# A change to a kernel

A Trainium2 kernel in raw Bass. Each change is traced through the code before it is run; then its result is given, and at the end why.

## The inputs

The reference program's inputs, by name, type and shape:

~~~text
L0_attn_hidden_states: float32 [8, 256, 256]
L0_attn_Wq: float32 [192, 256]
L0_attn_Wk: float32 [192, 256]
L0_attn_Wv: float32 [384, 256]
L0_attn_Wb: float32 [6, 256]
L0_attn_Wa: float32 [6, 256]
L0_attn_A_log: float32 [6]
L0_attn_dt_bias: float32 [6]
L0_attn_conv_wq: float32 [192, 4]
L0_attn_conv_wk: float32 [192, 4]
L0_attn_conv_wv: float32 [384, 4]
L0_attn_Wg: float32 [384, 256]
L0_attn_norm_w: float32 [64]
L0_attn_Wo: float32 [256, 384]
L0_ffn_weight: float32 [256, 256]
L0_ffn_rram_variation: float32 [256, 256]
~~~

## The kernel

This version passes the check below. Parts that the changes do not touch are left out, as marked.

~~~python
from contextlib import ExitStack
import concourse.bass as bass
from concourse import mybir
ALU = mybir.AluOpType
ACT = mybir.ActivationFunctionType
AX = mybir.AxisListType
F32 = mybir.dt.float32
I32 = mybir.dt.int32
BF16 = mybir.dt.bfloat16
P = 128
B, T, HID = 8, 256, 256
H, DK, DV, TAPS = 6, 32, 64, 4
CH = 32
NC = T // CH
PAIRS = B // 2
G3 = 3
U = G3 * NC
TOK = 2 * T
TT = TOK // P
KT = HID // P
CONV_TILES, GATE_TILES = 6, 3
VTILE_LO, VTILE_HI, VTILE_B = 3, 4, 5
HALF = CH // 2
CONV_DEPTH = 4
SLOT = [(j + CONV_DEPTH - 1) % CONV_DEPTH for j in range(CONV_TILES)]
UH = U // 2
EPS_K = 1e-6
EPS_O = 1e-5 * DK
EPS_LN = 1e-5
TH_X, TH_W, SC_W = 0.33, 0.2, 0.6
RSQRT_MAGIC = 0x5F3759DF
C_QUARTER, C_REP, C_TRI, C_STRICT, C_ONES, C_IDENT = 0, 4, 132, 260, 388, 516
C_UPPER, C_ROWA, C_ROWB, C_LESS_B, C_END = 644, 676, 677, 678, 679
class OwnResults:
    def __init__(self, eng, sem):
        self.eng, self.sem, self.n = eng, sem, 0
    def counted(self, instruction):
        self.n += 1
        instruction.then_inc(self.sem, 1)
        return self.n
    def until(self, n):
        self.eng.wait_ge(self.sem, n)
    def __call__(self, instruction):
        self.until(self.counted(instruction))
def program(nc, x, x_t, w_proj, w_conv, w_ab, a_log, dt_bias, norm_w, w_out, w_ffn, w_rram, consts, out):
    ctx = ExitStack()
    with ctx:
        def sb(name, shape, dt=F32):
            return ctx.enter_context(nc.sbuf_tensor(name, shape, dt))
        def pb(name, shape, dt=F32):
            return ctx.enter_context(nc.psum_tensor(name, shape, dt))
        def sem(name):
            return ctx.enter_context(nc.semaphore(name))
        def view(flat, start, *sizes, dt=F32):
            n = 1
            for size in sizes:
                n *= size
            words = n if dt == F32 else n // 2
            v = flat[:, start:start + words]
            if dt != F32:
                v = v.bitcast(dt)
            names = "abcde"[:len(sizes)]
            return v.rearrange(f"p ({' '.join(names)}) -> p {' '.join(names)}",
                               **dict(zip(names[1:], sizes[1:])))
        cst = sb("cst", [P, C_END])
# ... lines 66 to 71 left out
        nw = sb("nw", [P, GATE_TILES])
# ... lines 73 to 81 left out
        sub_buf = sb("sub_buf", [P, U * CH])
# ... lines 83 to 107 left out
        kc_tok = view(chunk_buf, 0, U, DK)
        qe_tok = view(sub_buf, 0, U, DK)
        kg_tok = sb("kg_tok", [P, 2, U, DK])
        kc_ch = sb("kc_ch", [P, 2, U, CH])
        qe_ch = sb("qe_ch", [P, 2, U, CH])
        gm = sb("gm", [P, U, CH])
        dexp = gm
        dt_m = sb("dt_m", [P, U, CH])
        x_m = view(chunk_buf, 0, U, CH)
        a_t = sb("a_t", [P, 2, U, CH])
        l16 = sb("l16", [P, HALF, CH])
        x12 = sb("x12", [P, U, CH])
        inv16 = sb("inv16", [P, HALF + 1, CH + 1])
        x16 = sb("x16", [P, CH, HALF])
        x16_t = sb("x16_t", [P, CH, HALF])
        prod16 = view(sub_buf, 0, (HALF // 2) * HALF)
        t_t = sb("t_t", [P, U, CH])
        p_sb = sb("p_sb", [P, U, CH])
        decay = sb("decay", [P, G3, NC])
        eps_o = sb("eps_o", [P, G3, NC])
        r_sb = sb("r_sb", [P, G3, DV])
        u_sb = sb("u_sb", [P, G3, DV])
        s_sb = sb("s_sb", [P, G3, DV])
        s_dec = sb("s_dec", [P, G3, DV])
        o_all = sb("o_all", [P, G3, NC, DV])
        o_sq = view(x1_buf, 0, U, DV)
        gate = view(gate_buf, 0, GATE_TILES, TOK)
        m_o = sb("m_o", [P, U])
        v_all = sb("v_all", [P, U + TT])
        r_all = sb("r_all", [P, U + TT])
        t_all = sb("t_all", [P, U + TT])
        (v_o, v_n), (r_o, r_n), (t_o, t_n) = ((t[:, 0:U], t[:, U:]) for t in (v_all, r_all, t_all))
        o_ch = view(conv_buf, 0, GATE_TILES, TOK)
# ... lines 141 to 149 left out
        UF = U // 2
# ... lines 151 to 154 left out
        end_x1 = kq[:, :, :, :].rearrange("p g k t -> p (g k t)")[:, 0:TT * HID].rearrange(
            "p (b s c) -> p b s c", b=2, s=2)
        end_pos = view(tok_buf, 0, 2, 2, HID, dt=BF16)
        end_xq = view(tok_buf, TT * HID // 2, 2, 2, HID, dt=BF16)
        end_xq_t = view(tok_buf, TT * HID, 2, 2 * KT * P, dt=BF16)
        pj = pb("pj", [P, 2, 512])
        fr = pb("fr", [P, 3, 512])
        pc = pb("pc", [P, 512])
        po = pb("po", [P, 512])
        pg = pb("pg", [P, 512])
        y_bank = (pg, pj[:, 1, :])
        turn_bank = (fr[:, 2, :], pj[:, 0, :])
        ld_const, ld_conv, ld_x0, ld_x, ld_wproj, ld_wrest, ld_small, ld_wout, ld_res, hid_moved = (
            sem(n) for n in ("ld_const", "ld_conv", "ld_x0", "ld_x", "ld_wproj", "ld_wrest", "ld_small",
                             "ld_wout", "ld_res", "hid_moved"))
        zeroed, vec_own, act_own, ffn_ready = (sem(n) for n in ("zeroed", "vec_own", "act_own", "ffn_ready"))
        proj_done, tile_out, silu_done, kc_part, on_scaled = (
            sem(n) for n in ("proj_done", "tile_out", "silu_done", "kc_part", "on_scaled"))
        conv_done = [sem(f"conv_done{j}") for j in range(CONV_TILES)]
        ab_done, abt_abs, soft_done, alog_exp, rep_in, rep_done, g_in, beta_in, cum_done, par_done = (
            sem(n) for n in ("ab_done", "abt_abs", "soft_done", "alog_exp", "rep_in",
                             "rep_done", "g_in", "beta_in", "cum_done", "par_done"))
        kq_tok_done, sq_done, park_done, gm_done, dexp_mm, dexp_done, dt_done, c2_done = (
            sem(n) for n in ("kq_tok_done", "sq_done", "park_done", "gm_done", "dexp_mm", "dexp_done",
                             "dt_done", "c2_done"))
        v_tok_done, kc_done, qe_done, kg_done, ga_mm, at_done, x_done, x12_done = (
            sem(n) for n in ("v_tok_done", "kc_done", "qe_done", "kg_done", "ga_mm", "at_done",
                             "x_done", "x12_done"))
        x16_done, p_mm, p_done, merge_mm, tt_done, decay_in = (
            sem(n) for n in ("x16_done", "p_mm", "p_done", "merge_mm", "tt_done", "decay_in"))
        ks_mm, r_done, u_mm, u_done, s_mm, s_done, sdec_done, o_mm, o_out = (
            sem(n) for n in ("ks_mm", "r_done", "u_mm", "u_done", "s_mm", "s_done", "sdec_done", "o_mm",
                             "o_out"))
        gate_mm, gate_done = (sem(n) for n in ("gate_mm", "gate_done"))
        osq_done, on_done, og_done, y_mm, y_in, xq_done, xqt_mm, xqt_done, ffn_mm, ffn_in, out_done = (
            sem(n) for n in ("osq_done", "on_done", "og_done", "y_mm", "y_in", "xq_done", "xqt_mm",
                             "xqt_done", "ffn_mm", "ffn_in", "out_done"))
        end_x, end_squared, end_gated, end_y, end_ternary = (
            sem(n) for n in ("end_x", "end_squared", "end_gated", "end_y", "end_ternary"))
        end_turned, end_moved, end_ffn, end_out, end_stored = (
            sem(n) for n in ("end_turned", "end_moved", "end_ffn", "end_out", "end_stored"))
        N_SMALL = 4
        block = ctx.enter_context(nc.Block())
        def after(eng, semaphore, count, k, per_pair):
            eng.wait_ge(semaphore, k * per_pair + count)
        def spread(kind, n):
            moves = []
            for q in range(4):
                rows = slice(32 * q, 32 * q + 32)
                src = fr[rows, 1 + n, 0:n_tiles // 2 * 8 * H].rearrange(
                    "p (k b n h c) -> p k b n h c", k=2, b=2, n=2, c=4)
# ... lines 206 to 210 left out
            return moves
        def first(k):
            return k == 0
        def last(k):
            return k == PAIRS - 1
        @block.sync
        def _(sp):
            sp.dma_start(wproj[:, :, 0:P], w_proj.rearrange("k p n -> p k n")[:, :, 0:P]).then_inc(ld_wproj, 16)
            sp.dma_start(xt[:, :, 0:TOK], x_t.rearrange("k p n -> p k n")[:, :, 0:TOK]).then_inc(ld_x0, 16)
            sp.dma_start(wproj[:, :, P:], w_proj.rearrange("k p n -> p k n")[:, :, P:]).then_inc(ld_wrest, 16)
            sp.dma_start(wab[:, :, :], w_ab.rearrange("k p n -> p k n")).then_inc(ld_small, 16)
            sp.dma_start(nw[:, :], norm_w).then_inc(ld_small, 16)
            sp.dma_start(alog[:, :], a_log.to_broadcast([P, H])).then_inc(ld_small, 16)
            sp.dma_start(dtb[:, :], dt_bias.to_broadcast([P, H])).then_inc(ld_small, 16)
            sp.dma_start(xt[:, :, TOK:], x_t.rearrange("k p n -> p k n")[:, :, TOK:]).then_inc(ld_x, 16)
            sp.dma_start(wf[:, :, :], w_ffn.rearrange("k p n -> p k n")).then_inc(hid_moved, 16)
            sp.dma_start(wr[:, :, :], w_rram.rearrange("k p n -> p k n")).then_inc(hid_moved, 16)
            sp.dma_start(wout[:, :, :], w_out.rearrange("k p n -> p k n")).then_inc(ld_wout, 16)
            x_pairs = x.rearrange("(q b) t c -> q (b t) c", b=2)
            out_pairs = out.rearrange("(q b) t c -> q (b t) c", b=2)
            def load_residual(k):
                after(sp, on_scaled, 1, k, 1)
                sp.dma_start(res[:, :, :], x_pairs[k, :, :].rearrange(
                    "(n p) c -> p n c", p=P)).then_inc(ld_res, 16)
            def store(k):
                for n in range(2):
                    after(sp, out_done, n + 1, k, 2)
                    sp.dma_start(out_pairs[k, n * T:(n + 1) * T, :].rearrange(
                        "(n p) c -> p n c", p=P), y_out[:, 2 * n:2 * n + 2, :]).then_inc(hid_moved, 16)
            load_residual(0)
            for k in range(1, PAIRS - 1):
                load_residual(k)
                store(k - 1)
            sp.wait_ge(tt_done, PAIRS)
            sp.dma_start(end_x1.rearrange("p b s c -> p (b s) c"), x_pairs[PAIRS - 1, :, :].rearrange(
                "(n p) c -> p n c", p=P)).then_inc(end_x, 16)
            out_last = out_pairs[PAIRS - 1, :, :].rearrange("(b s p) c -> p b s c", b=2, s=2)
            store(PAIRS - 2)
            for s in range(2):
                sp.wait_ge(end_out, 2 * (s + 1))
                sp.dma_start(out_last[:, :, s, :], end_hid[:, :, s, :]).then_inc(end_stored, 16)
            sp.wait_ge(hid_moved, 16 * 2 * PAIRS)
            sp.wait_ge(end_stored, 32)
        @block.tensor
        def _(pe):
            def by_head(out, stationary, moving, **flags):
                for h in range(4):
                    rows = slice(32 * h, 32 * h + 32)
                    mm = pe.matmul(out[rows], stationary[rows], moving[rows], **flags)
                return mm
            def project(k, j):
                if not first(k):
                    if j < 2:
                        after(pe, dexp_done, 0, k, 1)
                    if j == 1:
                        after(pe, y_in, 0, k - 1, 2)
                if not (first(k) and j < 2):
                    after(pe, tile_out, j - 1, k, CONV_TILES)
                for t in range(KT):
                    mm = pe.matmul(pj[:, j % 2, :], wproj[:, t, j * P:(j + 1) * P],
                                   xt[:, t, k * TOK:(k + 1) * TOK], start=(t == 0), stop=(t == KT - 1))
                mm.then_inc(proj_done, 1)
            def gates(k, j):
                if not first(k) or j > 0:
# ... lines 275 to 300 left out
            def merge(k):
                after(pe, x12_done, 1, k, 1)
                after(pe, x16_done, 1, k, 2)
                after(pe, at_done, 1, k, 1)
                for u in range(U):
                    mm = by_head(fr[:, 0, u * HALF:(u + 1) * HALF], x12[:, u, :], x16_t[:, u, :],
                                 start=True, stop=True)
                mm.then_inc(p_mm, 1)
            def merge_second(k):
                after(pe, x16_done, 2, k, 2)
                after(pe, p_done, 1, k, 1)
                for u in range(U):
                    mm = by_head(fr[:, 2, u * HALF:(u + 1) * HALF], p_sb[:, u, :], x16[:, u, :],
                                 start=True, stop=True)
                mm.then_inc(merge_mm, 1)
# ... lines 316 to 340 left out
            def to_state(k, c):
# ... lines 342 to 344 left out
                if c < NC - 1:
                    for g in range(G3):
                        mm = by_head(pc[:, g * DV:(g + 1) * DV], kg_tok[:, k % 2, g * NC + c, :], u_sb[:, g, :],
                                     start=True, stop=True)
                    mm.then_inc(s_mm, 1)
                if c == 0 and not first(k):
                    after(pe, o_out, 0, k, NC)
                for g in range(G3):
                    mm = by_head(po[:, g * DV:(g + 1) * DV], a_t[:, k % 2, g * NC + c, :], u_sb[:, g, :],
                                 start=(c == 0 and g == 0), stop=True, skip_group_check=True)
                mm.then_inc(o_mm, 1)
            def project_out(k, part):
                if part == 0:
                    after(pe, og_done, GATE_TILES, k, GATE_TILES)
                for n in range(2 * part, 2 * part + 2):
                    for j in range(GATE_TILES):
                        mm = pe.matmul(y_bank[part][:, (n % 2) * HID:(n % 2 + 1) * HID],
                                       o_ch[:, j, n * P:(n + 1) * P], wout[:, j, :],
                                       start=(j == 0), stop=(j == GATE_TILES - 1))
                    if n % 2:
                        mm.then_inc(y_mm, 1)
            def feed_forward(k):
                after(pe, xq_done, 1, k, 1)
                after(pe, gate_done, GATE_TILES, k, GATE_TILES)
                for n in range(TT):
                    for t in range(KT):
                        mm = pe.transpose(pg[:, :].bitcast(BF16)[:, (n * KT + t) * P:(n * KT + t + 1) * P],
                                          xq[:, n, t * P:(t + 1) * P], identb[:, :])
                mm.then_inc(xqt_mm, 1)
            def feed_forward_products(k, part):
                if part == 0:
# ... lines 376 to 378 left out
                for n in range(2 * part, 2 * part + 2):
# ... lines 380 to 384 left out
                    if n % 2:
                        mm.then_inc(ffn_mm, 1)
            def end_project_out(s):
                pe.wait_ge(end_gated, GATE_TILES * (s + 1))
                for b in range(2):
                    for j in range(GATE_TILES):
# ... lines 391 to 401 left out
            def end_feed_forward(s):
                pe.wait_ge(end_moved, s + 1)
                for b in range(2):
                    for t in range(KT):
                        for w in range(3):
                            mm = pe.matmul(fr[:, s, b * HID:(b + 1) * HID],
                                           end_xq_t[:, s, (b * KT + t) * P:(b * KT + t + 1) * P],
                                           wsplit[:, w, t, :], start=(t == 0 and w == 0),
                                           stop=(t == KT - 1 and w == 2))
                mm.then_inc(end_ffn, 1)
            def turn(k, front, tail):
                if front and not first(k):
                    project(k + 1, 0)
                if tail:
                    project_out(k - 1, 0)
                merge_second(k)
                if tail:
                    project_out(k - 1, 1)
                for c in range(NC):
                    from_state(k, c)
                    if front and c == 1:
                        project(k + 1, 3)
                    if tail and c == 2:
                        feed_forward_products(k - 1, 0)
                    if front and 6 <= c < 8:
                        gates(k, c - 5)
                    solve(k, c)
                    if front and c == 0:
                        project(k + 1, 1)
                    if tail and c == 1:
                        feed_forward(k - 1)
                    if front and c == 1:
                        project(k + 1, 4)
                    if tail and c == 2:
                        feed_forward_products(k - 1, 1)
                    if front and c == 2:
                        project(k + 1, 5)
                    if front and c == 3:
                        exponents(k + 1)
                    if front and c == 4:
                        chunk_products(k + 1, 0)
                    to_state(k, c)
                    if front and c == 4:
                        chunk_products(k + 1, 1)
                    if front and c == 5:
                        chunk_products(k + 1, 2)
                    if front and c == 5:
                        gates(k, 0)
                    if not front and 2 <= c < 5:
                        gates(k, c - 2)
                    if front and c == 0:
                        project(k + 1, 2)
                if front:
                    merge(k + 1)
            pe.wait_ge(ld_wproj, 16)
            pe.wait_ge(ld_x0, 16)
            project(0, 0)
            pe.wait_ge(ld_wrest, 16)
            for j in range(1, CONV_TILES):
                project(0, j)
            pe.wait_ge(ld_x, 16)
            pe.wait_ge(ld_small, 16 * N_SMALL)
            for n in range(B * T // P):
                for t in range(KT):
                    mm = pe.matmul(fr[:, 0, n * 2 * H:(n + 1) * 2 * H], xt[:, t, n * P:(n + 1) * P],
                                   wab[:, t, :], start=(t == 0), stop=(t == KT - 1))
            mm.then_inc(ab_done, 1)
# ... lines 469 to 501 left out
        def _(act):
            act.dma_start(wconv[:, :, :], w_conv.rearrange("j p m -> p j m")).then_inc(ld_conv, 16)
            act.dma_start(cst[:, :], consts).then_inc(ld_const, 16)
            def tile_out_of_psum(k, j):
                after(act, proj_done, j + 1, k, CONV_TILES)
                if not first(k) or j >= CONV_DEPTH:
                    after(act, silu_done, j + 1 - CONV_DEPTH if j >= CONV_DEPTH else 0, k, CONV_TILES)
                if not first(k) and j == 1:
                    after(act, y_mm, 0, k - 1, 2)
                bank = pj[:, j % 2, :].rearrange("p (b t) -> p b t", b=2)
                act.activation(raw[:, SLOT[j], :, TAPS - 1:], bank, ACT.Copy)
                act.activation(conv[:, SLOT[j], :, :], bank, ACT.Identity,
                               scale=wconv[:, j, TAPS - 1:TAPS]).then_inc(tile_out, 1)
            def silu(k, j):
                after(act, conv_done[j], 1, k, 1)
# ... lines 517 to 523 left out
                A, N = slice(0, 64), slice(64, P)
# ... lines 525 to 534 left out
                }[j]
                for rows, b, dst in moves:
                    src = slice(0, 2) if b is None else b
                    e = act.activation(dst, conv[rows, SLOT[j], src, :], ACT.Silu)
                e.then_inc(silu_done, 1)
            def exp_d(k):
                after(act, dexp_mm, 1, k, 1)
                for n in range(2):
                    e = act.activation(dexp[:, n * UH:(n + 1) * UH, :].rearrange("p u t -> p (u t)"),
                                       pj[:, n, 0:UH * CH], ACT.Exp)
                e.then_inc(dexp_done, 1)
            def square(k):
                after(act, kq_tok_done, 1, k, 1)
                if not first(k):
                    after(act, og_done, 0, k - 1, GATE_TILES)
                act.activation(sq_tok[:, :, :, :, :].rearrange("p g k c d -> p (g k c d)"),
                               kq_tok[:, :, :, :, :].rearrange("p g k c d -> p (g k c d)"),
                               ACT.Square).then_inc(sq_done, 1)
            def upper_right(k):
                after(act, x_done, 1, k, 1)
                if not first(k):
                    after(act, p_mm, 0, k, 1)
                act.activation(x12[:, :, HALF:CH], x_m[:, :, HALF:CH], ACT.Identity,
                               scale=cst[:, C_ROWA:C_ROWA + 1]).then_inc(x12_done, 1)
            def merge_out(k):
                if not first(k):
                    after(act, merge_mm, 0, k, 1)
                after(act, p_mm, 1, k, 1)
                act.activation(p_sb[:, :, 0:HALF], fr[:, 0, 0:U * HALF].rearrange("p (u t) -> p u t", u=U),
                               ACT.Copy).then_inc(p_done, 1)
            def handoff(k, front):
                if front and first(k):
                    tile_out_of_psum(k + 1, 0)
                merge_out(k)
                if front and not first(k):
                    tile_out_of_psum(k + 1, 0)
            def u_out(k, c):
                after(act, u_mm, c + 1, k, NC)
                act.activation(u_sb[:, :, :].rearrange("p g v -> p (g v)"), pc[:, 0:G3 * DV],
                               ACT.Copy).then_inc(u_done, 1)
            def o_out_of_psum(k, c):
                after(act, o_mm, c + 1, k, NC)
                if c == 0 and not first(k):
                    after(act, on_done, 0, k, 1)
                act.activation(o_all[:, :, c, :], po[:, 0:G3 * DV].rearrange("p (g v) -> p g v", g=G3),
                               ACT.Copy).then_inc(o_out, 1)
            def gate_silu(k, j):
                after(act, gate_mm, j + 1, k, GATE_TILES)
                if j == 0:
                    if not first(k):
                        after(act, og_done, 0, k, GATE_TILES)
                    if not last(k):
                        after(act, c2_done, 1, k + 1, 1)
                act.activation(gate[:, j, :], pg[:, :], ACT.Silu).then_inc(gate_done, 1)
            def o_square(k, front):
                after(act, o_out, NC, k, NC)
                after(act, gate_done, GATE_TILES, k, GATE_TILES)
                if front:
                    after(act, v_tok_done, 1, k + 1, 1)
                act.activation(o_sq.rearrange("p u v -> p (u v)"),
                               o_all[:, :, :, :].rearrange("p g c v -> p (g c v)"),
                               ACT.Square).then_inc(osq_done, 1)
            def end_square(s):
                act.wait_ge(o_out, (PAIRS - 1) * NC + (s + 1) * NC // 2)
                if s == 0:
                    act.wait_ge(merge_mm, PAIRS)
                chunks = slice(s * NC // 2, (s + 1) * NC // 2)
                act.activation(end_sq[:, :, chunks, :], o_all[:, :, chunks, :], ACT.Square).then_inc(end_squared, 1)
            def end_move(s):
                act.wait_ge(end_turned, s + 1)
                act.activation(end_xq_t[:, s, :], turn_bank[s].bitcast(BF16)[:, 0:2 * KT * P],
                               ACT.Copy).then_inc(end_moved, 1)
            def ternary_out(k):
                after(act, xqt_mm, 1, k, 1)
                act.activation(xq_t.rearrange("p n t q -> p (n t q)"),
                               pg[:, :].bitcast(BF16), ACT.Copy).then_inc(xqt_done, 1)
            def turn(k, front, tail):
                handoff(k, front)
                for c in range(NC):
                    if front and c == 2:
                        silu(k + 1, 2)
                    if front and c == 4:
                        square(k + 1)
                    if front and 6 <= c < 8:
                        gate_silu(k, c - 5)
                    if not front and 3 <= c < 6:
                        gate_silu(k, c - 3)
                    u_out(k, c)
                    if tail and c == 1:
                        ternary_out(k - 1)
                    if front and c == 0:
                        silu(k + 1, 0)
                    if front and c == 1:
                        silu(k + 1, 1)
                        tile_out_of_psum(k + 1, 3)
                    if front and c == 2:
                        tile_out_of_psum(k + 1, 4)
                        silu(k + 1, 3)
                    if front and c == 3:
                        silu(k + 1, 4)
                    o_out_of_psum(k, c)
                    if front and c == 5:
                        gate_silu(k, 0)
                    if not front and c == 3:
                        end_square(0)
                    if front and c == 0:
                        tile_out_of_psum(k + 1, 1)
                        tile_out_of_psum(k + 1, 2)
                    if front and c == 2:
                        tile_out_of_psum(k + 1, 5)
                    if front and c == 3:
                        exp_d(k + 1)
                        silu(k + 1, 5)
                    if front and c == 5:
                        upper_right(k + 1)
                if front:
                    o_square(k, front)
                else:
                    end_square(1)
            act.wait_ge(ld_conv, 16)
            act.wait_ge(zeroed, 4)
            for j in range(CONV_DEPTH):
                tile_out_of_psum(0, j)
            for j in range(CONV_DEPTH, CONV_TILES):
                silu(0, j - CONV_DEPTH)
                tile_out_of_psum(0, j)
            for j in range(CONV_TILES - CONV_DEPTH, CONV_TILES):
                silu(0, j)
# ... lines 663 to 689 left out
        def _(pool):
# ... lines 691 to 694 left out
            upper = cst[:, C_UPPER:C_UPPER + CH].unsqueeze(1).to_broadcast([P, U, CH])
            def units(v):
                return v.unsqueeze(2).to_broadcast([P, U, CH])
            def g_masked(k):
                after(pool, park_done, 1, k, 1)
                if not first(k):
                    after(pool, dt_done, 0, k, 1)
                pool.tensor_tensor(gm[:, :, :], units(park[:, 0, :]), upper, ALU.mult).then_inc(gm_done, 1)
            def d_masked(k):
                after(pool, dexp_done, 1, k, 1)
                if not first(k):
                    after(pool, at_done, 0, k, 1)
                pool.tensor_tensor(dt_m[:, :, :], dexp[:, :, :], upper, ALU.mult).then_inc(dt_done, 1)
            def decay_copied(k):
                after(pool, park_done, 1, k, 1)
                if not first(k):
                    after(pool, sdec_done, 0, k, NC - 2)
                pool.tensor_copy(decay[:, :, :].rearrange("p g c -> p (g c)"), park[:, 4, :]).then_inc(decay_in, 1)
            def decay_state(k, c):
                after(pool, s_done, c, k, NC - 1)
                after(pool, decay_in, 1, k, 1)
                pool.tensor_tensor(s_dec[:, :, :], s_sb[:, :, :],
                                   decay[:, :, c:c + 1].to_broadcast([P, G3, DV]),
                                   ALU.mult).then_inc(sdec_done, 1)
            def turn(k, front):
                for c in range(NC):
                    if 1 <= c < NC - 1:
                        decay_state(k, c)
                    if front and c == 2:
                        g_masked(k + 1)
                    if front and c == 4:
                        d_masked(k + 1)
                if front:
                    decay_copied(k + 1)
# ... lines 729 to 736 left out
        def _(dve):
            own = OwnResults(dve, vec_own)
            def rsqrt_estimate(y, v, t):
                own(dve.tensor_scalar(t.bitcast(I32), v.bitcast(I32), 1, None, ALU.logical_shift_right))
                own(dve.tensor_scalar(y.bitcast(I32), t.bitcast(I32), -1, RSQRT_MAGIC, ALU.mult, ALU.add))
            def rsqrt_newton(y, v, t):
                own(dve.tensor_tensor(t, y, y, ALU.mult))
                own(dve.scalar_tensor_tensor(out=t, in0=t, scalar=-0.5, in1=v, op0=ALU.mult, op1=ALU.mult))
                own(dve.scalar_tensor_tensor(out=y, in0=t, scalar=1.5, in1=y, op0=ALU.add, op1=ALU.mult))
            def rsqrt(y, v, t):
                rsqrt_estimate(y, v, t)
                for _ in range(3):
                    rsqrt_newton(y, v, t)
            def conv_taps(k, j):
                after(dve, tile_out, j + 1, k, CONV_TILES)
                for m in range(TAPS - 1):
                    d = SLOT[j]
                    e = dve.scalar_tensor_tensor(out=conv[:, d, :, :], in0=raw[:, d, :, m:m + T],
                                                 scalar=wconv[:, j, m:m + 1], in1=conv[:, d, :, :],
                                                 op0=ALU.mult, op1=ALU.add)
                    if m < TAPS - 2:
                        own(e)
                    else:
                        e.then_inc(conv_done[j], 1)
# ... lines 761 to 773 left out
            def pair_parameters(k):
                if not first(k):
                    after(dve, gm_done, 0, k, 1)
                    after(dve, decay_in, 0, k, 1)
                dve.tensor_copy(park[:, :, :], par[:, :, k * U:(k + 1) * U]).then_inc(park_done, 1)
# ... lines 779 to 794 left out
            def scaled_operands(k):
                def tokens(v):
                    return v.rearrange("p (g c) d -> p g c d", g=G3)
                def rows(v):
                    return v.rearrange("p (g c) -> p g c", g=G3).unsqueeze(3).to_broadcast([P, G3, NC, DK])
                if not first(k):
                    after(dve, x12_done, 0, k, 1)
                dve.tensor_tensor(tokens(kc_tok), kq_tok[:, :, 0, :, :], rows(fk[:, :]), ALU.mult).then_inc(kc_part, 1)
                dve.tensor_tensor(tokens(qe_tok), kq_tok[:, :, 1, :, :], rows(park[:, 2, :]),
                                  ALU.mult).then_inc(kc_part, 1)
                if k > 1:
                    after(dve, s_mm, 0, k - 1, NC - 1)
# ... lines 807 to 843 left out
            def inverse_to_rows(k):
                if not first(k):
                    after(dve, merge_mm, 0, k, 1)
                dve.transpose(x16_t[:, :, :].rearrange("p u i -> p i u"),
                              columns[:, :, :, :].rearrange("p c h i -> p i h c")).then_inc(x16_done, 1)
                dve.transpose(x16[:, :, :].rearrange("p u c -> p c u"),
                              columns[:, :, :, :].rearrange("p c h i -> p c (h i)")).then_inc(x16_done, 1)
            def inverse(k):
                def scale(v):
                    return v.unsqueeze(2).to_broadcast([P, U, HALF])
                after(dve, x16_done, 2, k, 2)
                if not first(k):
                    after(dve, u_mm, 0, k, NC)
                own(dve.tensor_tensor(t_t[:, :, 0:HALF], x16[:, 0:U, :], scale(norm_a[:, :]), ALU.mult))
                after(dve, merge_mm, 1, k, 1)
                right = t_t[:, :, HALF:CH]
                own(dve.scalar_tensor_tensor(out=right, in0=x16[:, 0:U, :], scalar=cst[:, C_ROWB:C_ROWB + 1],
                                             in1=fr[:, 2, 0:U * HALF].rearrange("p (u t) -> p u t", u=U),
                                             op0=ALU.mult, op1=ALU.subtract))
                dve.tensor_tensor(right, right, scale(norm[:, :]), ALU.mult).then_inc(tt_done, 1)
            def handoff(k, front, tail):
                dve.tensor_scalar(eps_o[:, :, :], ss[:, :, 1, :], EPS_O, EPS_O * EPS_K, ALU.mult, ALU.add)
                if front:
                    conv_taps(k + 1, 0)
                if tail:
                    attention_sum(k - 1, 0)
                inverse(k)
                if tail:
                    attention_sum(k - 1, 1)
            def residual(k, c):
                if c > 0:
                    after(dve, ks_mm, c, k, NC - 1)
                    after(dve, v_tok_done, 1, k, 1)
                    dve.tensor_tensor(r_sb[:, :, :], pc[:, 0:G3 * DV].rearrange("p (g v) -> p g v", g=G3),
                                      v_tok[:, k % 2, :, c, :, :].rearrange("p g h v -> p g (h v)"), ALU.add).then_inc(r_done, 1)
            def next_state(k, c):
# ... lines 880 to 888 left out
            def head_norm(k, tail):
                after(dve, osq_done, 1, k, 1)
                own(dve.tensor_reduce(m_o[:, :], o_sq, AX.X, ALU.add))
                own(dve.scalar_tensor_tensor(out=v_o, in0=m_o[:, :], scalar=1.0 / DV,
                                             in1=eps_o[:, :, :].rearrange("p g c -> p (g c)"),
                                             op0=ALU.mult, op1=ALU.add))
                if tail:
                    rsqrt(r_all[:, :], v_all[:, :], t_all[:, :])
                else:
                    rsqrt(r_o, v_o, t_o)
                units = o_all[:, :, :, :].rearrange("p g c v -> p (g c) v")
                dve.tensor_tensor(units, units, r_o.unsqueeze(2).to_broadcast([P, U, DV]),
                                  ALU.mult).then_inc(on_scaled, 1)
                after(dve, on_scaled, 1, k, 1)
                if not first(k):
                    after(dve, y_mm, 0, k, 2)
                for h in range(2):
                    own(dve.transpose(
                        o_ch[:, h, :].rearrange("p (c t) -> p c t", t=CH),
                        o_all[:, 0:2, :, h * 32:(h + 1) * 32].rearrange("p g c v -> p (g c) v")))
                for h in range(2):
                    for b in range(2):
                        e = dve.transpose(
                            o_ch[64 * h:64 * h + 64, 2, b * T:(b + 1) * T].rearrange("p (c t) -> p c t", t=CH),
                            o_all[64 * b:64 * b + 64, 2, :, h * 32:(h + 1) * 32])
                e.then_inc(on_done, 1)
            def gated(k):
                after(dve, on_done, 1, k, 1)
                after(dve, gate_done, GATE_TILES, k, GATE_TILES)
                for j in range(GATE_TILES):
                    dve.scalar_tensor_tensor(out=o_ch[:, j, :], in0=o_ch[:, j, :], scalar=nw[:, j:j + 1],
                                             in1=gate[:, j, :], op0=ALU.mult, op1=ALU.mult).then_inc(og_done, 1)
            def moments(src):
                for n in range(TT):
                    read = own.counted(dve.bn_stats(stats[:, n, :], src[:, n, :]))
                own.until(read)
                for n in range(TT):
                    read = own.counted(dve.bn_aggr(mv[:, n, :], stats[:, n, :]))
                own.until(read)
                own(dve.tensor_scalar(v_n, mv[:, :, 1], EPS_LN, None, ALU.add))
            def normalize(src, dst, done):
                for n in range(TT):
                    e = dve.tensor_scalar(dst[:, n, :], src[:, n, :], mv[:, n, 0:1], r_n[:, n:n + 1],
                                          ALU.subtract, ALU.mult)
                    if done is None:
                        own(e)
                    elif n % 2:
                        e.then_inc(done, 1)
            def attention_sum(k, n):
                if n == 0:
                    dve.wait_ge(ld_res, (k + 1) * 16)
                    after(dve, hid_moved, 32, k, 32)
                after(dve, y_mm, n + 1, k, 2)
                dve.tensor_tensor(hid[:, 2 * n:2 * n + 2, :].rearrange("p n c -> p (n c)"), y_bank[n][:, :],
                                  res[:, 2 * n:2 * n + 2, :].rearrange("p n c -> p (n c)"),
                                  ALU.add).then_inc(y_in, 1)
            def first_norm(k):
                after(dve, y_in, 2, k, 2)
                moments(hid)
                rsqrt(r_n, v_n, t_n)
            def ternary(k):
# ... lines 950 to 953 left out
                dve.scalar_tensor_tensor(out=xq[:, :, :], in0=x1[:, :, :], scalar=-TH_X, in1=pos[:, :, :],
                                         op0=ALU.is_lt, op1=ALU.subtract).then_inc(xq_done, 1)
            def feed_forward_sum(k):
                for n in range(2):
                    after(dve, ffn_mm, n + 1, k, 2)
                    dve.tensor_tensor(hid[:, 2 * n:2 * n + 2, :].rearrange("p n c -> p (n c)"), fr[:, n, :],
                                      x1[:, 2 * n:2 * n + 2, :].rearrange("p n c -> p (n c)"),
                                      ALU.add).then_inc(ffn_in, 1)
            head_v, head_r = ([a[:, UF:U], a[:, 0:UF]] for a in (v_all, r_all))
            def end_head_sums(s):
# ... lines 964 to 969 left out
            def end_head_scale(s):
                part = o_all[:, :, s * NC // 2:(s + 1) * NC // 2, :]
                factor = head_r[s].rearrange("p (g c) -> p g c", g=G3).unsqueeze(3)
                own(dve.tensor_tensor(part, part, factor.to_broadcast([P, G3, NC // 2, DV]), ALU.mult))
            def end_to_channels(s):
                chunks = slice(s * NC // 2, (s + 1) * NC // 2)
                dve.wait_ge(y_mm, 2 * (PAIRS - 1))
                for h in range(2):
                    for b in range(2):
# ... lines 979 to 985 left out
            def end_gate(s):
                dve.wait_ge(gate_done, GATE_TILES * PAIRS)
                for j in range(GATE_TILES):
                    o_half, g_half = (a[:, j, :].rearrange("p (b s t) -> p b s t", b=2, s=2)[:, :, s, :]
# ... lines 990 to 1024 left out
            def turn(k, front, tail):
# ... lines 1026 to 1079 left out
                    if front and c == 6:
                        for j in range(4, 8):
                            substitute(j)
                    if front and c == 7:
                        for j in range(12, HALF - 1):
                            substitute(j)
                        inverse_to_rows(k + 1)
                if front:
                    head_norm(k, tail)
                    gated(k)
                    if tail:
                        normalize(hid, y_out, out_done)
            dve.wait_ge(ld_conv, 16)
            for j in (0, 1):
                conv_taps(0, j)
            for j in range(2, CONV_TILES):
                conv_taps(0, j)
            dve.wait_ge(ld_small, 16 * N_SMALL)
            dve.wait_ge(ab_done, 1)
            own(dve.tensor_copy(ab[:, :, :].rearrange("p n h -> p (n h)"), fr[:, 0, 0:B * T // P * 2 * H]))
            z = ab[:, :, 0:H]
            own(dve.tensor_tensor(z, z, dtb[:, :].unsqueeze(1).to_broadcast([P, B * T // P, H]), ALU.add))
            own(dve.tensor_scalar(abt[:, :, H:], z, -1.0, None, ALU.mult))
            dve.tensor_tensor(abt[:, :, 0:H], z, abt[:, :, H:], ALU.min).then_inc(abt_abs, 1)
# ... lines 1104 to 1140 left out
            for s in range(3):
                own(dve.tensor_copy(wsplit[:, s, :, :], wf[:, :, :]))
                if s < 2:
                    own(dve.tensor_tensor(wf[:, :, :], wf[:, :, :], wsplit[:, s, :, :], ALU.subtract))
            dve.tensor_copy(identb[:, :], cst[:, C_IDENT:C_IDENT + P]).then_inc(ffn_ready, 1)
            turn(0, True, False)
            for k in range(1, PAIRS - 1):
# ... lines 1148 to 1158 left out
def constants():
    import numpy as np
    p = np.arange(P)[:, None]
    q = np.arange(P)[None, :]
    same = p // CH == q // CH
    c = np.zeros((P, C_END), np.float32)
    c[:, C_QUARTER:C_QUARTER + 4] = p // CH == np.arange(4)
    c[:, C_REP:C_REP + P] = p % CH == q % CH
    c[:, C_TRI:C_TRI + P] = same & (p <= q)
    c[:, C_STRICT:C_STRICT + P] = same & (p > q)
    c[:, C_ONES:C_ONES + P] = same
    c[:, C_IDENT:C_IDENT + P] = p == q
    c[:, C_UPPER:C_UPPER + CH] = p % CH <= np.arange(CH)
    c[:, C_ROWA:C_ROWA + 1] = p % CH < HALF
    c[:, C_ROWB:C_ROWB + 1] = p % CH >= HALF
    c[:, C_LESS_B:C_LESS_B + 1] = -1.0 * (p % CH >= HALF)
    return c
def kernel(L0_attn_hidden_states, L0_attn_Wq, L0_attn_Wk, L0_attn_Wv, L0_attn_Wb, L0_attn_Wa, L0_attn_A_log,
           L0_attn_dt_bias, L0_attn_conv_wq, L0_attn_conv_wk, L0_attn_conv_wv, L0_attn_Wg, L0_attn_norm_w,
           L0_attn_Wo, L0_ffn_weight, L0_ffn_rram_variation):
    import numpy as np
    import concourse.bacc as bacc
    from concourse.bass_utils import run_bass_kernel_spmd
    def whole(a):
        return np.ascontiguousarray(np.asarray(a))
    x = np.asarray(L0_attn_hidden_states)
    lo, hi = np.arange(DV // 2), np.arange(DV // 2, DV)
    v_rows = np.concatenate([h * DV + part for heads, part in
                             (((0, 1, 2, 3), lo), ((0, 1, 2, 3), hi), ((4, 5), lo), ((4, 5), hi)) for h in heads])
    a_rows, b_rows = np.arange(4 * DK), np.arange(4 * DK, H * DK)
    def tiles(q, k, v):
        q, k, v = np.asarray(q), np.asarray(k), np.asarray(v)
        return np.concatenate([q[a_rows], k[a_rows], q[b_rows], k[b_rows], v[v_rows]])
    w_proj = np.concatenate([tiles(L0_attn_Wq, L0_attn_Wk, L0_attn_Wv), np.asarray(L0_attn_Wg)[v_rows]])
    arrays = {
        "x": x,
        "x_t": x.reshape(B * T, HID).T.reshape(KT, P, B * T),
        "w_proj": w_proj.T.reshape(KT, P, -1),
        "w_conv": tiles(L0_attn_conv_wq, L0_attn_conv_wk, L0_attn_conv_wv).reshape(CONV_TILES, P, TAPS),
        "w_ab": np.concatenate([np.asarray(L0_attn_Wa), np.asarray(L0_attn_Wb)]).T.reshape(KT, P, 2 * H),
        "a_log": np.asarray(L0_attn_A_log).reshape(1, H),
        "dt_bias": np.asarray(L0_attn_dt_bias).reshape(1, H),
        "norm_w": np.asarray(L0_attn_norm_w)[v_rows % DV].reshape(GATE_TILES, P).T,
        "w_out": np.asarray(L0_attn_Wo).T[v_rows].reshape(GATE_TILES, P, HID),
        "w_ffn": np.asarray(L0_ffn_weight).T.reshape(KT, P, HID),
        "w_rram": np.asarray(L0_ffn_rram_variation).T.reshape(KT, P, HID),
        "consts": constants(),
    }
    arrays = {name: whole(a) for name, a in arrays.items()}
    nc = bacc.Bacc("TRN2", target_bir_lowering=False, num_devices=1)
    aps = {name: nc.dram_tensor(name, a.shape, mybir.dt.from_np(a.dtype), kind="ExternalInput").ap()
           for name, a in arrays.items()}
    out = nc.dram_tensor("out", (B, T, HID), F32, kind="ExternalOutput").ap()
    program(nc, **aps, out=out)
    return run_bass_kernel_spmd(nc, [arrays], core_ids=[0]).results[0]["out"]
~~~

## The check

Each version is built for the chip and then run in the instruction-level simulator with its race detector on. The run must end, and the outputs must be finite and agree with the reference within bounds. A version can fail by a data race, a semaphore race, a deadlock, NaN or inf, wrong values, a read of memory that it has not written, or a refusal by the build. The simulator fills memory that was never written with NaN and refuses most reads of bytes that still belong to an earlier tile. The race detector takes semaphore waits and drains, with what follows from them, as order. Queue order serves between TensorE's matmuls and transposes, except in the row-tile case below; on another engine it does not order a compute instruction's write after an earlier compute instruction's read, whatever the distance. It also counts as data races, when nothing orders them, two engines on one PSUM bank and 32-partition quadrant, reads included; two matmuls from different row tiles of one tiling mode into one bank and quadrant; and two Pool instructions in which different Q7 cores both read or both write the same 16 partitions, the cores being counted from each operand's start partition. A wait on an engine's compute instruction covers its earlier compute instructions. Most reads of SBUF or PSUM bytes last written under another tensor's name are refused, padding included.

## Change 1, to the kernel above

~~~diff
--- before.py
+++ after.py
@@ -24,13 +24,14 @@
 CONV_DEPTH = 4
 SLOT = [(j + CONV_DEPTH - 1) % CONV_DEPTH for j in range(CONV_TILES)]
 UH = U // 2
+GATED = 4
 EPS_K = 1e-6
 EPS_O = 1e-5 * DK
 EPS_LN = 1e-5
 TH_X, TH_W, SC_W = 0.33, 0.2, 0.6
 RSQRT_MAGIC = 0x5F3759DF
 C_QUARTER, C_REP, C_TRI, C_STRICT, C_ONES, C_IDENT = 0, 4, 132, 260, 388, 516
-C_UPPER, C_ROWA, C_ROWB, C_LESS_B, C_END = 644, 676, 677, 678, 679
+C_UPPER, C_ROWA, C_ROWB, C_LESS_B, C_EYE, C_END = 644, 676, 677, 678, 679, 711
 class OwnResults:
     def __init__(self, eng, sem):
         self.eng, self.sem, self.n = eng, sem, 0
@@ -120,6 +121,7 @@
         inv16 = sb("inv16", [P, HALF + 1, CH + 1])
         x16 = sb("x16", [P, CH, HALF])
         x16_t = sb("x16_t", [P, CH, HALF])
+        r_diag = view(sub_buf, 0, U, CH)
         prod16 = view(sub_buf, 0, (HALF // 2) * HALF)
         t_t = sb("t_t", [P, U, CH])
         p_sb = sb("p_sb", [P, U, CH])
@@ -163,13 +165,14 @@
         po = pb("po", [P, 512])
         pg = pb("pg", [P, 512])
         y_bank = (pg, pj[:, 1, :])
+        head_bank = (pc[:, :], po[:, :], fr[:, 1, 0:T], pg[:, 0:T])
         turn_bank = (fr[:, 2, :], pj[:, 0, :])
         ld_const, ld_conv, ld_x0, ld_x, ld_wproj, ld_wrest, ld_small, ld_wout, ld_res, hid_moved = (
             sem(n) for n in ("ld_const", "ld_conv", "ld_x0", "ld_x", "ld_wproj", "ld_wrest", "ld_small",
                              "ld_wout", "ld_res", "hid_moved"))
         zeroed, vec_own, act_own, ffn_ready = (sem(n) for n in ("zeroed", "vec_own", "act_own", "ffn_ready"))
-        proj_done, tile_out, silu_done, kc_part, on_scaled = (
-            sem(n) for n in ("proj_done", "tile_out", "silu_done", "kc_part", "on_scaled"))
+        proj_done, tile_out, silu_done, kc_part, r_diag_done = (
+            sem(n) for n in ("proj_done", "tile_out", "silu_done", "kc_part", "r_diag_done"))
         conv_done = [sem(f"conv_done{j}") for j in range(CONV_TILES)]
         ab_done, abt_abs, soft_done, alog_exp, rep_in, rep_done, g_in, beta_in, cum_done, par_done = (
             sem(n) for n in ("ab_done", "abt_abs", "soft_done", "alog_exp", "rep_in",
@@ -186,8 +189,8 @@
             sem(n) for n in ("ks_mm", "r_done", "u_mm", "u_done", "s_mm", "s_done", "sdec_done", "o_mm",
                              "o_out"))
         gate_mm, gate_done = (sem(n) for n in ("gate_mm", "gate_done"))
-        osq_done, on_done, og_done, y_mm, y_in, xq_done, xqt_mm, xqt_done, ffn_mm, ffn_in, out_done = (
-            sem(n) for n in ("osq_done", "on_done", "og_done", "y_mm", "y_in", "xq_done", "xqt_mm",
+        osq_done, turn_mm, og_done, y_mm, y_in, xq_done, xqt_mm, xqt_done, ffn_mm, ffn_in, out_done = (
+            sem(n) for n in ("osq_done", "turn_mm", "og_done", "y_mm", "y_in", "xq_done", "xqt_mm",
                              "xqt_done", "ffn_mm", "ffn_in", "out_done"))
         end_x, end_squared, end_gated, end_y, end_ternary = (
             sem(n) for n in ("end_x", "end_squared", "end_gated", "end_y", "end_ternary"))
@@ -229,7 +232,7 @@
             x_pairs = x.rearrange("(q b) t c -> q (b t) c", b=2)
             out_pairs = out.rearrange("(q b) t c -> q (b t) c", b=2)
             def load_residual(k):
-                after(sp, on_scaled, 1, k, 1)
+                after(sp, r_diag_done, 1, k, 1)
                 sp.dma_start(res[:, :, :], x_pairs[k, :, :].rearrange(
                     "(n p) c -> p n c", p=P)).then_inc(ld_res, 16)
             def store(k):
@@ -353,9 +356,25 @@
                     mm = by_head(po[:, g * DV:(g + 1) * DV], a_t[:, k % 2, g * NC + c, :], u_sb[:, g, :],
                                  start=(c == 0 and g == 0), stop=True, skip_group_check=True)
                 mm.then_inc(o_mm, 1)
+            def heads_to_channels(k):
+                after(pe, r_diag_done, 1, k, 1)
+                for h in range(2):
+                    for g in range(2):
+                        for c in range(NC):
+                            t = g * T + c * CH
+                            mm = by_head(head_bank[h][:, t:t + CH], o_all[:, g, c, h * 32:(h + 1) * 32],
+                                         r_diag[:, g * NC + c, :], start=True, stop=True)
+                    mm.then_inc(turn_mm, 1)
+                for c in range(NC):
+                    for h in range(2):
+                        for q in range(4):
+                            rows, at = slice(32 * q, 32 * q + 32), 64 * h + 32 * (q % 2)
+                            mm = pe.matmul(head_bank[2 + q // 2][at:at + 32, c * CH:(c + 1) * CH], o_all[rows, 2, c, h * 32:(h + 1) * 32],
+                                           r_diag[rows, 2 * NC + c, :], start=True, stop=True)
+                mm.then_inc(turn_mm, 1)
             def project_out(k, part):
                 if part == 0:
-                    after(pe, og_done, GATE_TILES, k, GATE_TILES)
+                    after(pe, og_done, GATED, k, GATED)
                 for n in range(2 * part, 2 * part + 2):
                     for j in range(GATE_TILES):
                         mm = pe.matmul(y_bank[part][:, (n % 2) * HID:(n % 2 + 1) * HID],
@@ -410,8 +429,6 @@
                                            stop=(t == KT - 1 and w == 2))
                 mm.then_inc(end_ffn, 1)
             def turn(k, front, tail):
-                if front and not first(k):
-                    project(k + 1, 0)
                 if tail:
                     project_out(k - 1, 0)
                 merge_second(k)
@@ -452,7 +469,10 @@
                     if front and c == 0:
                         project(k + 1, 2)
                 if front:
+                    if not last(k + 1):
+                        project(k + 2, 0)
                     merge(k + 1)
+                    heads_to_channels(k)
             pe.wait_ge(ld_wproj, 16)
             pe.wait_ge(ld_x0, 16)
             project(0, 0)
@@ -546,7 +566,7 @@
             def square(k):
                 after(act, kq_tok_done, 1, k, 1)
                 if not first(k):
-                    after(act, og_done, 0, k - 1, GATE_TILES)
+                    after(act, og_done, 0, k - 1, GATED)
                 act.activation(sq_tok[:, :, :, :, :].rearrange("p g k c d -> p (g k c d)"),
                                kq_tok[:, :, :, :, :].rearrange("p g k c d -> p (g k c d)"),
                                ACT.Square).then_inc(sq_done, 1)
@@ -566,8 +586,6 @@
                 if front and first(k):
                     tile_out_of_psum(k + 1, 0)
                 merge_out(k)
-                if front and not first(k):
-                    tile_out_of_psum(k + 1, 0)
             def u_out(k, c):
                 after(act, u_mm, c + 1, k, NC)
                 act.activation(u_sb[:, :, :].rearrange("p g v -> p (g v)"), pc[:, 0:G3 * DV],
@@ -575,14 +593,14 @@
             def o_out_of_psum(k, c):
                 after(act, o_mm, c + 1, k, NC)
                 if c == 0 and not first(k):
-                    after(act, on_done, 0, k, 1)
+                    after(act, turn_mm, 0, k, GATE_TILES)
                 act.activation(o_all[:, :, c, :], po[:, 0:G3 * DV].rearrange("p (g v) -> p g v", g=G3),
                                ACT.Copy).then_inc(o_out, 1)
             def gate_silu(k, j):
                 after(act, gate_mm, j + 1, k, GATE_TILES)
                 if j == 0:
                     if not first(k):
-                        after(act, og_done, 0, k, GATE_TILES)
+                        after(act, og_done, 0, k, GATED)
                     if not last(k):
                         after(act, c2_done, 1, k + 1, 1)
                 act.activation(gate[:, j, :], pg[:, :], ACT.Silu).then_inc(gate_done, 1)
@@ -649,6 +667,8 @@
                         upper_right(k + 1)
                 if front:
                     o_square(k, front)
+                    if not last(k + 1):
+                        tile_out_of_psum(k + 2, 0)
                 else:
                     end_square(1)
             act.wait_ge(ld_conv, 16)
@@ -896,28 +916,21 @@
                     rsqrt(r_all[:, :], v_all[:, :], t_all[:, :])
                 else:
                     rsqrt(r_o, v_o, t_o)
-                units = o_all[:, :, :, :].rearrange("p g c v -> p (g c) v")
-                dve.tensor_tensor(units, units, r_o.unsqueeze(2).to_broadcast([P, U, DV]),
-                                  ALU.mult).then_inc(on_scaled, 1)
-                after(dve, on_scaled, 1, k, 1)
+                dve.tensor_tensor(r_diag, cst[:, C_EYE:C_EYE + CH].unsqueeze(1).to_broadcast([P, U, CH]),
+                                  r_o.unsqueeze(2).to_broadcast([P, U, CH]), ALU.mult).then_inc(r_diag_done, 1)
+            def gated(k):
+                after(dve, gate_done, GATE_TILES, k, GATE_TILES)
                 if not first(k):
                     after(dve, y_mm, 0, k, 2)
-                for h in range(2):
-                    own(dve.transpose(
-                        o_ch[:, h, :].rearrange("p (c t) -> p c t", t=CH),
-                        o_all[:, 0:2, :, h * 32:(h + 1) * 32].rearrange("p g c v -> p (g c) v")))
-                for h in range(2):
-                    for b in range(2):
-                        e = dve.transpose(
-                            o_ch[64 * h:64 * h + 64, 2, b * T:(b + 1) * T].rearrange("p (c t) -> p c t", t=CH),
-                            o_all[64 * b:64 * b + 64, 2, :, h * 32:(h + 1) * 32])
-                e.then_inc(on_done, 1)
-            def gated(k):
-                after(dve, on_done, 1, k, 1)
-                after(dve, gate_done, GATE_TILES, k, GATE_TILES)
-                for j in range(GATE_TILES):
-                    dve.scalar_tensor_tensor(out=o_ch[:, j, :], in0=o_ch[:, j, :], scalar=nw[:, j:j + 1],
+                for j in range(2):
+                    after(dve, turn_mm, j + 1, k, GATE_TILES)
+                    dve.scalar_tensor_tensor(out=o_ch[:, j, :], in0=head_bank[j], scalar=nw[:, j:j + 1],
                                              in1=gate[:, j, :], op0=ALU.mult, op1=ALU.mult).then_inc(og_done, 1)
+                after(dve, turn_mm, GATE_TILES, k, GATE_TILES)
+                for b in range(2):
+                    half = slice(b * T, (b + 1) * T)
+                    dve.scalar_tensor_tensor(out=o_ch[:, 2, half], in0=head_bank[2 + b], scalar=nw[:, 2:3],
+                                             in1=gate[:, 2, half], op0=ALU.mult, op1=ALU.mult).then_inc(og_done, 1)
             def moments(src):
                 for n in range(TT):
                     read = own.counted(dve.bn_stats(stats[:, n, :], src[:, n, :]))
@@ -1171,6 +1184,7 @@
     c[:, C_UPPER:C_UPPER + CH] = p % CH <= np.arange(CH)
     c[:, C_ROWA:C_ROWA + 1] = p % CH < HALF
     c[:, C_ROWB:C_ROWB + 1] = p % CH >= HALF
+    c[:, C_EYE:C_EYE + CH] = p % CH == np.arange(CH)
     c[:, C_LESS_B:C_LESS_B + 1] = -1.0 * (p % CH >= HALF)
     return c
 def kernel(L0_attn_hidden_states, L0_attn_Wq, L0_attn_Wk, L0_attn_Wv, L0_attn_Wb, L0_attn_Wa, L0_attn_A_log,
~~~

### Trace

1. The hunks in order.
 - Constants: `GATED = 4`, `C_EYE = 679`, `C_END = 711`. `cst` grows by 32 words per partition.
 - Views: `r_diag` covers words 0..767 of `sub_buf`. `head_bank` names `pc`, `po`, `fr[:, 1, 0:T]` and `pg[:, 0:T]`.
 - Semaphores: `on_scaled` becomes `r_diag_done`, `on_done` becomes `turn_mm`.
 - Sync: `load_residual` waits on `r_diag_done`.
 - Tensor: new `heads_to_channels`; `project_out` counts `og_done` by 4; `project` of tile 0 moves from the start of a turn to the end of the turn before, ahead of `merge(k + 1)`.
 - Scalar: `square` and `gate_silu` count by 4; `o_out_of_psum` waits on `turn_mm`; `tile_out_of_psum(k + 2, 0)` follows `o_square`.
 - Vector: the scaling and transposes go, `r_diag` is built, and `gated` reads the PSUM banks.
 - `constants()` fills `C_EYE`.

2. Does the product compute the old transpose? The stationary operand is `o_all[:, g, c, h*32:...]` for one 32-row head (tokens by values), and the moving one is the diagonal `r_diag[:, g * NC + c, :]`. The output is values by tokens, each token scaled by its own `r`. `r_o` is ordered g then c, as `m_o` was from `o_sq`, so the unit index agrees. For h=0: g=0,c=0 lands at column 0, g=0,c=7 at 224, g=1,c=7 at 480..511. All 512 columns are written, in the order of the old `(c t)` view.

3. Third tile: the old code sent partitions 64b+32r to 64h+32r, columns b*T+c*CH. The new one has q=2b+r, `at = 64 * h + 32 * (q % 2)` and bank `2 + q // 2`. With q=3, h=1 the result is `pg` partitions 96..127, which is b=1, r=1. `gated` writes `o_ch[:, 2, half]` from `head_bank[2 + b]`. Every partition and all 256 columns are covered, so the layout is the same.

4. Do different row tiles meet in one bank and quadrant? In `by_head`, row tile h writes quadrant h only. In the third loop, `fr` bank 1 gets row tile 0 in quadrants 0 and 2, and row tile 1 in quadrants 1 and 3. `pg` gets row tile 2 in 0 and 2, row tile 3 in 1 and 3. No quadrant of a bank is fed by two row tiles within this function. The Trainium skill's page on the TensorE allows tile position (32i, 32j) from the operands' start partitions, so the off-diagonal tiles are legal.

5. Are the four banks free when these matmuls begin? PE waits `r_diag_done` k+1. That Vector instruction follows `osq_done`, raised by `o_square`, which comes after ScalarE's `u_out` (pc), `o_out_of_psum` (po), `ternary_out` and `gate_silu` (pg). Vector's reads of pc in `residual` precede `head_norm` too. `attention_sum(k - 1, 0)` on pg is in `handoff`. `feed_forward_sum(k - 1)` on `fr[:, 1]` sits in left-out lines of `turn`; with a tail, `head_norm` takes `rsqrt(r_all...)` with the second norm's variance in it, so that sum must precede it. Earlier row-tile matmuls whose results were consumed there are ordered by the same wait. `chunk_products` banks are left out; `merge` waits `at_done` before `heads_to_channels` in any case.

6. Are the banks read before PE reuses them? `gated` raises `og_done` twice for j=0,1 and twice for the halves, 4 per pair. The next turn opens with `project_out(k - 1, 0)`, which waits 4*k before writing pg; all later PE writes to pc, po and fr follow in queue. For k=1 that is 4, for the last turn k=3 it is 12. While Vector reads pc after `turn_mm` 1, PE writes po; after 2 it writes fr bank 1 and pg. No shared bank.

7. `turn_mm`: the h loop raises it twice, the last loop once, so 3 per pair, equal to `GATE_TILES`. `o_out_of_psum(1, 0)` waits for 3 before overwriting `o_all`. That closes the overwrite against PE's reads and, through `r_diag_done` and `osq_done`, against `o_square`.

8. `sub_buf` under `r_diag`: U*CH = 768 words, exactly its size, and the tensor name is the same. Earlier users `qe_tok` and `prod16` have left-out readers (`scaled_operands`, `substitute`); if on Vector, the `own` waits in `head_norm` cover them. The next overwrite comes after `after(dve, turn_mm, GATE_TILES, k, GATE_TILES)` in the same queue, hence after PE's reads. Closed for the printed lines.

9. `o_ch` shares `conv_buf`. It spans words 0..1535, slots 0..2 of four. `SLOT` is [3,0,1,2,3,0]; tile 0 of the next pair goes to slot 3, outside `o_ch`. So `tile_out_of_psum(k + 2, 0)` may run while `gated` writes. `silu_done` ≥ 6(k+2) makes slot 3's old tile finished, with its taps. Tile 1 into slot 0 still waits `y_mm` ≥ 2(k+1). ScalarE's silus of pair k+1 precede `o_square`, so `gated` cannot overwrite a slot being read. The moved `after(dve, y_mm, 0, k, 2)` still precedes the first write of `o_ch`.

10. Does the earlier `project(k + 2, 0)` write pj bank 0 too soon? It waits `dexp_done` ≥ k+2, so `exp_d(k+1)` has read both banks, and `tile_out` ≥ 6(k+2)-1, so tile 4 of pair k+1 has left bank 0. It no longer sits behind merge's `at_done`; that would matter only if `chunk_products` used pj. Its body is left out: three parts for G3=3, each 2*NC*CH = 512 columns, fit the three banks of `fr`, but this is not shown. `y_bank[1]` is pj bank 1, not bank 0.

11. Which pairs? Turn 0 now projects pair 2, turn 1 pair 3, turn 2 nothing because `last(3)`. Pair 1 tile 0 is outside `turn` as before, and its evacuation stays in `handoff` for k=0. Each tile is projected and copied once.

12. Can the new order wait in a ring? PE's project needs ScalarE's earlier turn work; merge needs `x12_done`, `x16_done`, `at_done`, all earlier than `head_norm`. `o_square` precedes the wait for `proj_done`. Vector reaches `r_diag`, PE answers with `turn_mm`, Vector gates. `merge_out(k+1)` then waits `p_mm`, issued already. No ring.

13. Operand rules: one PSUM input in each `scalar_tensor_tensor`, the output in SBUF, fp32. `cst` has the 32 eye columns from the DMA, with shape 711 on both sides. `load_residual` still waits at the same point of Vector's queue. Any left-out wait on `og_done` in threes would be weakened; none is printed.

14. No printed line yields a fault. The riskiest access is `project(k + 2, 0)` into pj bank 0, closed by the `dexp_done` and `tile_out` waits unless left-out code reads that bank. Next is reuse of the head banks, closed by `og_done` at 4 per pair. The forecast is a pass, with a data race as the residual risk.

Verdict before the run: it passes the check (chance of passing: 82 in 100).

### Result

The version passed the check.

## Why change 1 passed

A near version failed with a data race:

~~~text
PsumBankConflict: PSUM bank conflict (core 0): PE WRITE(fr) and the earlier PE WRITE(fr) both use PSUM bank 3, partitions 0-31, and nothing orders them: the earlier instruction is PE instruction #1126 and engine PE is only synchronized with PE instructions through #899. PSUM collision: two Tensor Engine matmuls from different row tiles (stationary operands at SBUF partitions 0 and 64, tiling mode 32x32) write the same PSUM bank quadrant (partitions 0-31 and 0-31) without ordering. The PE array runs different row tiles of one tiling mode concurrently; on trn2 this is NRT error 1004 (PSUM_COLLISION) at 4 or more fp32 columns per matmul and silently wrong sums at 1-2 columns.
[cut]
~~~

From that version to this one (the hunks that bear on the fault; 5 others are left out):

~~~diff
--- before.py
+++ after.py
@@ -165,5 +166,5 @@
         pg = pb("pg", [P, 512])
         y_bank = (pg, pj[:, 1, :])
-        head_bank = (pc[:, :], po[:, :], fr[:, 1, :])
+        head_bank = (pc[:, :], po[:, :], fr[:, 1, 0:T], pg[:, 0:T])
         turn_bank = (fr[:, 2, :], pj[:, 0, :])
         ld_const, ld_conv, ld_x0, ld_x, ld_wproj, ld_wrest, ld_small, ld_wout, ld_res, hid_moved = (
@@ -368,12 +369,11 @@
                     for h in range(2):
                         for q in range(4):
-                            rows, t = slice(32 * q, 32 * q + 32), q // 2 * T + c * CH
-                            at = 64 * h + 32 * (q % 2)
-                            mm = pe.matmul(head_bank[2][at:at + 32, t:t + CH], o_all[rows, 2, c, h * 32:(h + 1) * 32],
+                            rows, at = slice(32 * q, 32 * q + 32), 64 * h + 32 * (q % 2)
+                            mm = pe.matmul(head_bank[2 + q // 2][at:at + 32, c * CH:(c + 1) * CH], o_all[rows, 2, c, h * 32:(h + 1) * 32],
                                            r_diag[rows, 2 * NC + c, :], start=True, stop=True)
                 mm.then_inc(turn_mm, 1)
             def project_out(k, part):
                 if part == 0:
-                    after(pe, og_done, GATE_TILES, k, GATE_TILES)
+                    after(pe, og_done, GATED, k, GATED)
                 for n in range(2 * part, 2 * part + 2):
                     for j in range(GATE_TILES):
@@ -923,8 +923,13 @@
                 if not first(k):
                     after(dve, y_mm, 0, k, 2)
-                for j in range(GATE_TILES):
+                for j in range(2):
                     after(dve, turn_mm, j + 1, k, GATE_TILES)
                     dve.scalar_tensor_tensor(out=o_ch[:, j, :], in0=head_bank[j], scalar=nw[:, j:j + 1],
                                              in1=gate[:, j, :], op0=ALU.mult, op1=ALU.mult).then_inc(og_done, 1)
+                after(dve, turn_mm, GATE_TILES, k, GATE_TILES)
+                for b in range(2):
+                    half = slice(b * T, (b + 1) * T)
+                    dve.scalar_tensor_tensor(out=o_ch[:, 2, half], in0=head_bank[2 + b], scalar=nw[:, 2:3],
+                                             in1=gate[:, 2, half], op0=ALU.mult, op1=ALU.mult).then_inc(og_done, 1)
             def moments(src):
                 for n in range(TT):
~~~

The easiest place to break was the third loop of `heads_to_channels`, where four 32-row tiles feed only two output quadrants for each `h`. With `at = 64 * h + 32 * (q % 2)`, q=0 and q=2 share quadrant 0 for h=0; q=1 and q=3 share quadrant 1. For h=1 the pairs share quadrants 2 and 3.

The near version sent all four to `head_bank[2]`, then `fr[:, 1, :]`. Its distinct columns, `q // 2 * T + c * CH`, did not separate the bank. The message names stationary operands at partitions 0 and 64, both writing partitions 0-31 of bank 3 from `fr`, which fits q=0 and q=2 with h=0.

Here `head_bank[2 + q // 2]` keeps row tiles 0 and 1 in `fr[:, 1, 0:T]` and moves row tiles 2 and 3 to `pg[:, 0:T]`, so each bank and quadrant gets one row tile. `gated` reads the two halves separately after the third `turn_mm`, and PE reuses `pg` only after `after(pe, og_done, GATED, k, GATED)`.

The deciding rule, that different row tiles of one tiling mode may not write one bank and quadrant unordered, stands in the message and in the Trainium skill's PSUM page.

The trace in hindsight. The forecast was right. Step 4 decided it: it lists the row tiles per bank and quadrant and finds one each, exactly what the near version lacked. Steps 5 to 7 close the banks' reuse, with 4 `og_done` and 3 `turn_mm` per pair, which recount correctly. Step 5 infers from `rsqrt(r_all...)`, its call being left out, that `feed_forward_sum` precedes `head_norm`; step 8 leaves open the unprinted readers of `sub_buf`; step 10 guesses the banks of `chunk_products`; step 13 leaves open unprinted waits on `og_done`. The pass settles these doubts for the simulator's check; a run on the chip is not run.

To carry over. When single 32-row matmuls send outputs to quadrants other than their own, tabulate row tile against PSUM bank and output quadrant: two row tiles of one tiling mode in one cell need ordering or separate banks or quadrants, and disjoint columns do not help.
